# A change to a kernel

A Trainium2 kernel in raw Bass. Each change is traced through the code before it is run; then its result is given, and at the end why.

## The inputs

From the reference program:

~~~python
kernel_name = 'mk_hybrid_d1_jaxref_r8_484a71'
~~~

The reference program's inputs, by name, type and shape:

~~~text
L0_attn_a_x: float32 [4, 256, 512]
L0_attn_a_w_attn: float32 [1536, 512]
L0_attn_a_w_proj: float32 [512, 512]
L0_attn_a_adapter_wte: float32 [10, 512]
L0_attn_a_gating: float32 [1]
L0_attn_b_in_proj_w: float32 [18560, 512]
L0_attn_b_conv_w: float32 [10240, 1, 4]
L0_attn_b_conv_b: float32 [10240]
L0_attn_b_dt_bias: float32 [128]
L0_attn_b_A_log: float32 [128]
L0_attn_b_D: float32 [128]
L0_attn_b_norm_w: float32 [8192]
L0_attn_b_out_w: float32 [512, 8192]
L0_ffn_weight: float32 [512, 512]
L0_ffn_bias: float32 [512]
L0_ffn_centroids: float32 [64, 512]
L0_ffn_assignments: int32 [512]
~~~

## The kernel

This version passes the check below. Parts that the changes do not touch are left out, as marked.

~~~python
from contextlib import ExitStack
import numpy as np
import concourse.bass as bass
from concourse import mybir
F32 = mybir.dt.float32
F32R = mybir.dt.float32r
BF16 = mybir.dt.bfloat16
I32 = mybir.dt.int32
ALU = mybir.AluOpType
ACT = mybir.ActivationFunctionType
AX = mybir.AxisListType
P = 128
B, T, C = 4, 256, 512
ROWS = B * T
NT = ROWS // P
KT = C // P
EPS = 1e-5
MASKED = -1e30
HEADS, HD = 32, 16
# ... lines 20 to 23 left out
NCL = 64
# ... lines 25 to 27 left out
PAIRS = MH // 2 // MG
NXT = MH * MP // P
GHEADS = MH // MG
BLK = 3 * P
# ... lines 32 to 36 left out
def layernorm_stats(nc, dve, x, t, stats, mv, s, base):
    dve.bn_stats(stats[:, t, :], x[:, t, :]).then_inc(s["stat"], 1)
    dve.wait_ge(s["stat"], 2 * (base + t) + 1)
    dve.bn_aggr(mv[:, t, :], stats[:, t, :]).then_inc(s["stat"], 1)
def layernorm_rstd(pool, t, mv, mhalf, s, base):
    pool.wait_ge(s["stat"], 2 * (base + t + 1))
    pool.tensor_scalar(mv[:, t, 1:2], mv[:, t, 1:2], EPS, None, ALU.add).then_inc(s["veps"], 1)
    pool.wait_ge(s["veps"], base + t + 1)
    pool.tensor_tensor(mv[:, t, 1:2], mv[:, t, 1:2], mhalf[:, 0:1], ALU.pow).then_inc(s["rstd"], 1)
    pool.wait_ge(s["rstd"], base + t + 1)
# ... lines 47 to 49 left out
def build_layernorm(nc, sh, ctx, tag, bank0, n=NT, into=None, banks=2, xn=None):
    ln = Shared()
    ln.n = n
    ln.stats = ctx.enter_context(nc.sbuf_tensor(tag + "_stats", [P, NT, 6], F32))
    ln.mv = ctx.enter_context(nc.sbuf_tensor(tag + "_mv", [P, NT, 2], F32))
    ln.xn = xn
    if xn is None:
        ln.xn = ctx.enter_context(nc.sbuf_tensor(tag + "_xn", [P, 2, C], F32))
    ln.hi, ln.lo = into or [ctx.enter_context(nc.sbuf_tensor(tag + name, [P, KT, n * P], F32R))
                            for name in ("_xnT_hi", "_xnT_lo")]
    ln.bank0 = bank0
    ln.s = {k: sh.sem(f"{tag}_{k}") for k in ("stat", "veps", "rstd", "shift", "xn", "turned", "hi", "lo")}
# ... lines 62 to 70 left out
    def turn_pe(pe, t):
        pe.wait_ge(ln.s["xn"], t + 1)
        at_least(pe, ln.s["lo"], t + 1 - banks)
        for k in range(KT):
            last = pe.transpose(sh.ps[:, ln.bank0 + t % banks, k * P:(k + 1) * P],
                                ln.xn[:, t % 2, k * P:(k + 1) * P], sh.ident[:, :])
        last.then_inc(ln.s["turned"], 1)
    def place(t):
        return slice((t % ln.n) * P, (t % ln.n + 1) * P)
    def psum(t):
        return sh.ps[:, ln.bank0 + t % banks, :].rearrange("p (k c) -> p k c", k=KT)
    def hi_act(act, t):
        act.wait_ge(ln.s["turned"], t + 1)
        act.copy(ln.hi[:, :, place(t)], psum(t)).then_inc(ln.s["hi"], 1)
    def lo_dve(dve, t):
        dve.wait_ge(ln.s["hi"], t + 1)
        dve.tensor_tensor(ln.lo[:, :, place(t)], psum(t), ln.hi[:, :, place(t)].bitcast(F32),
                          ALU.subtract).then_inc(ln.s["lo"], 1)
    ln.stats_dve, ln.rstd_pool, ln.normalize_act = stats_dve, rstd_pool, normalize_act
    ln.turn_pe, ln.hi_act, ln.lo_dve, ln.place = turn_pe, hi_act, lo_dve, place
    return ln
def three_pass(pe, out, lhs, rhs, tiles=KT, fresh=True):
    for k in range(tiles):
        (lh, ll), (rh, rl) = lhs(k), rhs(k)
        pe.matmul(out, lh, rh, start=(fresh and k == 0), stop=False)
        pe.matmul(out, lh, rl, start=False, stop=False)
        last = pe.matmul(out, ll, rh, start=False, stop=(k == tiles - 1))
    return last
def build_attention(nc, sh, ins):
    with ExitStack() as ctx:
        def sb(name, shape, dt=F32):
            return ctx.enter_context(nc.sbuf_tensor("att_" + name, shape, dt))
        sem = lambda name: sh.sem("att_" + name)
        ps, x = sh.ps, sh.x
# ... lines 105 to 117 left out
        def isb(name, shape, dt=F32):
            return inner.enter_context(nc.sbuf_tensor("att_" + name, shape, dt))
        with inner:
# ... lines 121 to 134 left out
            made, misc = sem("made"), sem("misc_in")
# ... lines 136 to 139 left out
            turned, turn_out = sem("turned"), sem("turn_out")
# ... lines 141 to 155 left out
            def _(sp):
                def load_x(t):
                    sp.dma_start(x[:, t, :], ins["x"][t * P:(t + 1) * P, :]).then_inc(sh.x_arrived[t], 16)
# ... lines 159 to 183 left out
            def _(pool):
# ... lines 185 to 193 left out
                pool.memset(sh.mhalf[:, :], -0.5).then_inc(made, 1)
                pool.memset(sh.ident[:, :], 0.0).then_inc(made, 1)
                pool.memset(sh.zeros[:, :], 0.0).then_inc(made, 1)
                pool.wait_ge(made, 3)
                pool.affine_select(out=sh.ident[:, :], in_=sh.ident[:, :], compare_op=ALU.not_equal, fill=1.0,
                                   base=0, pattern=[[-1, P]], channel_multiplier=1).then_inc(made, 1)
# ... lines 200 to 207 left out
                for t in range(NT):
# ... lines 209 to 212 left out
                    if t == 0:
                        lo_split(8)
                        lo_split(10)
                        pool.affine_select(out=sh.mask_qk[:, :], in_=sh.zeros[:, :], compare_op=ALU.is_ge,
                                           fill=MASKED, base=0, pattern=[[-1, P]], channel_multiplier=1)\
                            .then_inc(made, 1)
                        pool.wait_ge(made, 4)
                        pool.tensor_copy(sh.ident16[:, :], sh.ident[:, :]).then_inc(made, 1)
# ... lines 221 to 234 left out
            def _(act):
                act.dma_start(cos[:, :, :], ins["cos"]).then_inc(misc, 16)
                act.dma_start(sin[:, :, :], ins["sin"]).then_inc(misc, 16)
                act.dma_start(gate[:, :], ins["gating"].partition_broadcast(P)).then_inc(misc, 16)
                def split_hi(n):
                    c, k = chunks[n]
                    act.wait_ge(w_in[n % NRAW], 16 * (n // NRAW + 1))
                    act.copy(wq_hi[:, c, k, :], wq_raw[:, n % NRAW, :]).then_inc(w_hi_done, 1)
# ... lines 243 to 247 left out
                def turn_to(dst, t, which, half):
                    act.wait_ge(turned, 4 * t + 2 * which + half + 1)
# ... lines 250 to 258 left out
                act.dma_start(pre_raw[:, :, 0:NPRE], ins["prefix_T"]).then_inc(misc, 16)
# ... lines 260 to 364 left out
            def _(pe):
# ... lines 366 to 373 left out
                def project(t, c, first, end):
# ... lines 375 to 377 left out
                    if first == 0:
                        if t == 0:
                            wait_lo(pe, KT * (c + 1))
# ... lines 381 to 386 left out
                        if c == 0:
                            pe.wait_ge(ln.s["lo"], t + 1)
# ... lines 389 to 392 left out
                def turn(t, which, half):
# ... lines 394 to 399 left out
                    last.then_inc(turned, 1)
                def scores(u):
                    b, hg = units[u]
                    if u == 0:
                        pe.wait_ge(made, 6)
# ... lines 405 to 427 left out
                pe.wait_ge(made, 4)
                ln.turn_pe(pe, 0)
                for t in range(NT):
# ... lines 431 to 439 left out
                    if t + 1 < NT:
                        ln.turn_pe(pe, t + 1)
# ... lines 442 to 469 left out
                for g in range(HG):
                    last = pe.transpose(ps[:, 0, g * NPRE:(g + 1) * NPRE], ak_rows[:, 4 * g:4 * g + 4, :],
                                        sh.ident[0:NPRE, 0:NPRE])
                last.then_inc(ad_turned, 1)
        probs = sb("probs", [P, 3, 4, BLK])
        yT = sb("yT", [P, 2, HG, T])
        w_raw = sb("wp_raw", [P, 2, C])
        w_hi, w_lo = sb("wp_hi", [P, KT, C], F32R), sb("wp_lo", [P, KT, C], F32R)
# ... lines 478 to 484 left out
        y_hi, y_lo = sb("y_hi", [P, 2, KT, P], F32R), sb("y_lo", [P, 2, KT, P], F32R)
        wp_in = [sem(f"wp_in{k}") for k in range(KT)]
# ... lines 487 to 521 left out
        def _(sp):
            for k in range(KT):
                at_least(sp, wp_lo, k - 1)
                sp.dma_start(w_raw[:, k % 2, :], ins["w_proj_T"][k * P:(k + 1) * P, :]).then_inc(wp_in[k], 16)
        @block.gpsimd
        def _(pool):
# ... lines 528 to 533 left out
            for i in range(NI):
                pool.wait_ge(exped, i + 1)
                for cols in (slice(0, P), slice(T, BLK)):
                    diag = probs[:, i % 3, :, cols]
                    last = pool.affine_select(out=diag, in_=diag, compare_op=ALU.is_ge, fill=0.0, base=0,
                                              pattern=[[0, 4], [1, P]], channel_multiplier=-1)
                last.then_inc(causal, 1)
                if i < KT:
                    split_w(i)
        @block.scalar
        def _(act):
            for i in range(n_steps):
                if i < NI:
                    act.wait_ge(scored2, i + 1)
                    at_least(act, pv, i - 2)
                    act.activation(probs[:, i % 3, :, :], ps[:, 0:4, 0:BLK], ACT.Exp).then_inc(exped, 1)
# ... lines 550 to 555 left out
        def _(dve):
            def bank(n):
                return ps[:, 6 + n % 2, :]
            def run(stage, t):
                n = first_use[(stage, t)]
                dve.wait_ge(aux, n + uses[stage])
                if stage == "m_turn":
                    cols = qT[:, :, t * P:(t + 1) * P]
                    dve.tensor_tensor(cols, cols, bank(n)[:, 0:P].unsqueeze(1).broadcast_to([P, HG, P]),
                                      ALU.add).then_inc(aux_free, 1)
                elif stage == "a_scores":
# ... lines 567 to 572 left out
                elif stage == "a_turn":
# ... lines 574 to 581 left out
                elif stage == "a_values":
# ... lines 583 to 586 left out
                elif stage == "y_turn":
                    half_of = [bank(n + half).rearrange("p (h c) -> p h c", c=SLOT) for half in range(2)]
                    hs = [slice(16 * half, 16 * half + 16) for half in range(2)]
# ... lines 590 to 600 left out
                elif stage == "y_turn2":
                    src = bank(n).rearrange("p (k c) -> p k c", k=KT)
# ... lines 603 to 606 left out
                elif stage == "project":
# ... lines 608 to 610 left out
            for i in range(n_steps):
# ... lines 612 to 615 left out
                if 0 <= j < NI:
                    dve.wait_ge(pv, j + 1)
                    dve.tensor_copy(yT[:, (j // HG) % 2, j % HG, :], ps[:, 4 + j % 2, 0:T]).then_inc(pv_out, 1)
# ... lines 619 to 621 left out
        def _(pe):
            def scores(i):
# ... lines 624 to 627 left out
                for s in range(4):
                    out, r = ps[:, s, :], slice(32 * s, 32 * s + 32)
                    pe.matmul(out[:, 0:T], kT[r, hg, b * T:b * T + P], qT[r, hg, b * T:(b + 1) * T],
                              start=True, stop=False, skip_group_check=True)
                    last = pe.matmul(out[:, T:BLK], kT[r, hg, b * T + P:(b + 1) * T], qT[r, hg, b * T + P:(b + 1) * T],
                              start=False, stop=True, skip_group_check=True)
                last.then_inc(scored2, 1)
            def values(i):
# ... lines 636 to 638 left out
                for s in range(4):
                    out, h = ps[32 * s:32 * s + 32, 4 + i % 2, 0:T], 4 * hg + s
                    pe.matmul(out, v[:, 2 * b, h, :], probs[:, i % 3, s, 0:T], start=True, stop=False)
                    last = pe.matmul(out[:, P:T], v[:, 2 * b + 1, h, :], probs[:, i % 3, s, T:BLK],
                                     start=False, stop=True)
                last.then_inc(pv, 1)
            def run(stage, t):
                n = first_use[(stage, t)]
                b, tb = t // 2, slice((t % 2) * P, (t % 2 + 1) * P)
                if stage == "a_turn":
                    pe.wait_ge(a_exp, t + 1)
                elif stage == "a_values":
                    pe.wait_ge(aux_free, first_use[("a_turn", t)] + 1)
                elif stage == "y_turn":
                    pe.wait_ge(pv_out, HG * (b + 1))
                elif stage == "y_turn2":
                    pe.wait_ge(y_ready, t + 1)
                elif stage == "project":
                    pe.wait_ge(wp_lo, KT)
                    pe.wait_ge(aux_free, first_use[("y_turn2", t)] + 1)
                for part in range(uses[stage]):
                    at_least(pe, aux_free, n + part - 1)
                    out = ps[:, 6 + (n + part) % 2, :]
                    if stage == "m_turn":
                        last = pe.transpose(out[:, 0:P], qmax[:, t, :], sh.ident[:, :])
                    elif stage == "a_scores":
# ... lines 665 to 667 left out
                    elif stage == "a_turn":
                        for g in range(PG):
                            last = pe.transpose(out[0:8 * NPRE, g * P:(g + 1) * P], ea[:, t % 2, 8 * g:8 * g + 8, :],
                                                sh.ident[:, :])
                    elif stage == "a_values":
# ... lines 673 to 675 left out
                    elif stage == "y_turn":
                        for g in range(4):
                            last = pe.transpose(out[:, g * P:(g + 1) * P], yT[:, b % 2, 4 * part + g, tb],
                                                sh.ident[:, :])
                    elif stage == "y_turn2":
                        for k in range(KT):
                            last = pe.transpose(out[:, k * P:(k + 1) * P], y[:, t % 2, 8 * k:8 * k + 8, :],
                                                sh.ident[:, :])
                    elif stage == "project":
                        last = three_pass(pe, out, lambda k: (y_hi[:, t % 2, k, :], y_lo[:, t % 2, k, :]),
# ... lines 686 to 698 left out
                    run(*job)
SOFT = 8
def ffn_parts(nc, sh, ctx, tag, m, ln, logit_banks, dense_banks):
    f = Shared()
# ... lines 703 to 709 stand in the diff
    LAST = 2 * SOFT + 2
    def half_of(h):
        return slice(4 * h, 4 * h + 4)
    def logits_of(h):
        return ps[:, logit_banks[h], 0:4 * NCL].rearrange("p (t c) -> p t c", c=NCL)
    def w_high(act, k):
        act.wait_ge(f.w_in, 16)
        act.copy(m.w_hi[:, k, :], m.w_raw[:, k, :]).then_inc(f.w_hi_done, 1)
    def w_low(engine, k):
# ... lines 719 to 733 stand in the diff
        three_pass(pe, bank, lambda k: (ln.hi[:, k, ln.place(t)], ln.lo[:, k, ln.place(t)]),
                   lambda k: (m.w_hi[:, k, :], m.w_lo[:, k, :]), fresh=False).then_inc(dense, 1)
    def turn_best(pe, h):
        pe.wait_ge(sm, SOFT * h + 6)
        pe.transpose(ps[0:NCL, ln.bank0, h * P:(h + 1) * P], m.best[:, h, :], sh.ident[:, :]).then_inc(best_T, 1)
    def spread_mask(pe):
        pe.wait_ge(sm, LAST)
        pe.matmul(ps[:, ln.bank0 + 1, :], m.chosen, sh.one_hot[:, :], start=True, stop=True).then_inc(mask_ps, 1)
    def exp_half(act, h):
        act.wait_ge(sm, SOFT * h + 2)
        act.activation(m.prob[:, half_of(h), :], m.prob[:, half_of(h), :], ACT.Exp, scale=1.0 / TEMPERATURE)\
           .then_inc(ex, 1)
    def wait_x(engine, t):
        engine.wait_ge(f.x_odd if t % 2 else f.x_even, t // 2 + 1)
    def add_part(engine, t):
        engine.wait_ge(dense_read, t + 1)
        engine.tensor_tensor(x[:, t, :], x[:, t, :], m.part[:, t % 4, :], ALU.add)\
# ... lines 751 to 757 stand in the diff
                          m.row[:, 0, rows].unsqueeze(2).broadcast_to([P, 4, NCL]), ALU.subtract).then_inc(sm, 1)
    def best_half(dve, h):
        rows, prob = half_of(h), m.prob[:, half_of(h), :]
        dve.wait_ge(ex, h + 1)
        dve.tensor_reduce(m.row[:, 1, rows], prob, AX.X, ALU.add).then_inc(sm, 1)
        dve.wait_ge(sm, SOFT * h + 3)
        dve.reciprocal(m.row[:, 2, rows], m.row[:, 1, rows]).then_inc(sm, 1)
        dve.wait_ge(sm, SOFT * h + 4)
        dve.tensor_tensor(prob, prob, m.row[:, 2, rows].unsqueeze(2).broadcast_to([P, 4, NCL]), ALU.mult)\
           .then_inc(sm, 1)
        dve.wait_ge(sm, SOFT * h + 5)
        dve.tensor_reduce(m.best[:, h, :], prob.rearrange("p t c -> p c t"), AX.X, ALU.max).then_inc(sm, 1)
        dve.tensor_reduce(m.row[:, 0, rows], prob, AX.X, ALU.max).then_inc(sm, 1)
        dve.wait_ge(sm, SOFT * h + 7)
        dve.tensor_scalar(m.row[:, 3, rows], m.row[:, 0, rows], THRESHOLD, None, ALU.is_gt).then_inc(sm, 1)
    def cluster_mask(dve):
        dve.wait_ge(best_T, 2)
        dve.tensor_reduce(m.best_c, ps[0:NCL, ln.bank0, 0:2 * P], AX.X, ALU.max).then_inc(sm, 1)
        dve.wait_ge(sm, LAST - 1)
        dve.tensor_scalar(m.chosen, sh.zeros[0:NCL, :], m.best_c[:, 0:1], THRESHOLD, ALU.add, ALU.is_gt)\
           .then_inc(sm, 1)
# ... lines 779 to 781 left out
    def take_dense(dve, t):
        dve.wait_ge(dense, t + 1)
        if t >= 4:
            wait_x(dve, t - 4)
        dve.scalar_tensor_tensor(out=m.part[:, t % 4, :], in0=ps[:, dense_banks[t % len(dense_banks)], :],
                                 scalar=m.row[:, 3, t:t + 1], in1=m.mask, op0=ALU.mult, op1=ALU.mult)\
           .then_inc(dense_read, 1)
    def rows_pool(pool):
# ... lines 790 to 814 stand in the diff
            ln.stats_dve(dve, t)
        for t in range(NT):
            if t + 3 < NT:
# ... lines 818 to 827 stand in the diff
        cluster_mask(dve)
        for t in range(NT):
            take_dense(dve, t)
            if t % 2:
                add_part(dve, t)
    def rows_act(act, between):
        ln.normalize_act(act, 0)
        for t in range(NT):
# ... lines 836 to 844 stand in the diff
    return f
def build_ffn(nc, sh, ins):
    with ExitStack() as ctx:
        def sb(name, shape, dt=F32):
            return ctx.enter_context(nc.sbuf_tensor("ffn1_" + name, shape, dt))
        sem = lambda name: sh.sem("ffn1_" + name)
        m = Shared()
        m.w_raw, m.w_hi, m.w_lo = sb("w_raw", [P, KT, C]), sb("w_hi", [P, KT, C], F32R), sb("w_lo", [P, KT, C], F32R)
        m.prob, m.row, m.best = sb("prob", [P, NT, NCL]), sb("row", [P, 4, NT]), sb("best", [P, 2, NCL])
        m.best_c, m.chosen = sb("best_c", [NCL, 1])[:, :], sb("chosen", [NCL, P], BF16)[:, :]
# ... lines 855 to 861 stand in the diff
        bias_in, bias_done = sem("bias_in"), sem("bias_done")
        ln = build_layernorm(nc, sh, ctx, "ffn1_ln", 6)
        f = ffn_parts(nc, sh, ctx, "ffn1", m, ln, (2, 1), (3, 4, 5, 0, 2))
# ... lines 865 to 876 stand in the diff
            pool.wait_ge(bias_done, 1)
            pool.tensor_copy(sh.two_ones[:, :], two_ones[:, :]).then_inc(bias_done, 1)
            for t in range(4):
                ln.rstd_pool(pool, t)
            pool.wait_ge(c_done, 1)
            pool.tensor_tensor(sh.c_lo[:, :, :], c_raw[:, :, :], sh.c_hi[:, :, :].bitcast(F32), ALU.subtract)\
# ... lines 883 to 890 left out
            pool.affine_select(out=bias[:, :], in_=bias_high[:, :].bitcast(F32), compare_op=ALU.is_ge, fill=0.0,
                               base=0, pattern=[[0, C]], channel_multiplier=-1).then_inc(bias_done, 1)
            ln.rstd_pool(pool, 5)
            pool.affine_select(out=bias_low[:, :], in_=bias_low[:, :], compare_op=ALU.is_ge, fill=0.0,
                               base=-1, pattern=[[0, C]], channel_multiplier=1).then_inc(bias_done, 1)
            pool.wait_ge(bias_done, 6)
            pool.tensor_tensor(sh.bias_parts[:, :], bias[:, :], bias_low[:, :], ALU.add).then_inc(bias_done, 1)
            ln.rstd_pool(pool, 6)
            f.w_low(pool, 0)
            ln.rstd_pool(pool, 7)
# ... lines 901 to 907 stand in the diff
                .then_inc(hot, 1)
            f.rows_pool(pool)
        @block.scalar
        def _(act):
            def between(t):
                if t == 0:
                    act.wait_ge(c_in, 16)
                    act.copy(sh.c_hi[:, :, :], c_raw[:, :, :]).then_inc(c_done, 1)
                if 2 <= t < 2 + KT:
                    f.w_high(act, t - 2)
            f.rows_act(act, between)
# ... lines 919 to 922 left out
        def _(pe):
            def before_mask():
                pe.wait_ge(hot, 2)
            def before_logits():
                pe.wait_ge(c_done, 2)
            def before_dense():
                pe.wait_ge(bias_done, 7)
            f.rows_pe(pe, (), before_logits, before_dense, before_mask)
# ... lines 931 to 949 left out
def build_mixer(nc, sh, ins, out):
    with ExitStack() as ctx:
        def sb(name, shape, dt=F32):
            return ctx.enter_context(nc.sbuf_tensor("mix_" + name, shape, dt))
        sem = lambda name: sh.sem("mix_" + name)
        ps, x = sh.ps, sh.x
        w_stream, wo_stream = ins["w_in_stream"], ins["w_out_T"]
        cum_rows = nc.dram_tensor("cum_rows", (MH, ROWS), F32, kind="Internal").ap()
        xnT_hi = sb("xnT_hi", [P, KT, ROWS], F32R)
        xnT_lo = sb("xnT_lo", [P, KT, ROWS], F32R)
# ... lines 960 to 964 left out
        w_raw = sb("w_raw", [P, RAW, KT * P])
        w_split = sb("w_split", [P, 2, 2, KT, P], F32R)
# ... lines 967 to 978 left out
        with ExitStack() as inner:
            def isb(name, shape, dt=F32):
                return inner.enter_context(nc.sbuf_tensor("mdt_" + name, shape, dt))
            ln = build_layernorm(nc, sh, inner, "mln", 6, into=(xnT_hi, xnT_lo))
            wd_raw, wd_hi, wd_lo = isb("dt_raw", [P, KT, P]), isb("dt_hi", [P, KT, P], F32R), isb("dt_lo", [P, KT, P], F32R)
            head = isb("head", [MH, 3])
            z, e, s1, w2, pl = (isb(n, [MH, ROWS]) for n in ("z", "e", "s1", "w2", "poly"))
            dt, da, cum, ones = (isb(n, [MH, ROWS]) for n in ("dt", "da", "cum", "ones"))
            made, w_in, c_in, w_done = sem("dt_made"), sem("dt_w_in"), sem("dt_c_in"), sem("dt_w_done")
            proj, step, ex, moved = sem("dt_proj"), sem("dt_step"), sem("dt_exp"), sem("dt_moved")
            turned = sem("dt_turned")
# ... lines 990 to 992 left out
            def _(sp):
                sp.dma_start(wd_raw[:, :, :].rearrange("p k c -> p (k c)"), w_stream[0, :, :]).then_inc(w_in, 16)
                sp.dma_start(head[:, 0:1], ins["dt_bias"].unsqueeze(1)).then_inc(c_in, 16)
                sp.dma_start(head[:, 1:2], ins["A_log"].unsqueeze(1)).then_inc(c_in, 16)
                sp.dma_start(consts[:, :, :], ins["consts"]).then_inc(c_in, 16)
                sp.dma_start(lead_w[:, :], ins["lead_w"]).then_inc(c_in, 16)
                sp.dma_start(norm_w[:, :, :], ins["norm_w"]).then_inc(c_in, 16)
                for n in range(1, RAW + 1):
                    sp.dma_start(w_raw[:, n % RAW, :], w_stream[n, :, :]).then_inc(w_arrived[n % RAW], 16)
                sp.wait_ge(c_in, 5 * 16)
# ... lines 1003 to 1006 left out
            def _(pool):
# ... lines 1008 to 1014 left out
                pool.memset(ones[:, :], 1.0).then_inc(made, 1)
# ... lines 1016 to 1018 left out
            def _(act):
                ln.normalize_act(act, 0)
                for t in range(NT):
# ... lines 1022 to 1024 left out
                    if t == 1:
                        act.wait_ge(w_in, 16)
                        act.copy(wd_hi[:, :, :], wd_raw[:, :, :]).then_inc(w_done, 1)
                act.wait_ge(c_in, 5 * 16)
                act.activation(head[:, 2:3], head[:, 1:2], ACT.Exp).then_inc(ex, 1)
                for half in range(2):
                    cols = slice(half * 512, (half + 1) * 512)
                    act.wait_ge(proj, half + 1)
                    act.activation(e[:, cols], ps[:, half, :], ACT.Abs, bias=head[:, 0:1]).then_inc(ex, 1)
                    act.activation(z[:, cols], ps[:, half, :], ACT.Relu, bias=head[:, 0:1]).then_inc(ex, 1)
                act.wait_ge(ex, 5)
                act.activation(e[:, :], e[:, :], ACT.Exp, scale=-1.0).then_inc(ex, 1)
            @block.vector
            def _(dve):
# ... lines 1039 to 1049 left out
                dve.wait_ge(ex, 6)
# ... lines 1051 to 1063 left out
                dve.wait_ge(made, 1)
                for b in range(B):
                    tb = slice(b * T, (b + 1) * T)
                    chained(dve.tensor_tensor_scan(cum[:, tb], ones[:, tb], da[:, tb], 0.0, ALU.mult, ALU.add))
                for n in range(4):
                    dve.wait_ge(turned, n + 1)
# ... lines 1070 to 1073 left out
            def _(pe):
                for t in range(NT):
                    ln.turn_pe(pe, t)
                pe.wait_ge(w_done, 2)
                for half in range(2):
                    pe.wait_ge(ln.s["lo"], 4 * half + 4)
                    cols = slice(half * 512, (half + 1) * 512)
                    three_pass(pe, ps[:, half, :], lambda k: (wd_hi[:, k, :], wd_lo[:, k, :]),
                               lambda k: (xnT_hi[:, k, cols], xnT_lo[:, k, cols])).then_inc(proj, 1)
                pe.wait_ge(ex, 5)
                for n in (1, 2):
                    pe.wait_ge(w_lo_done, n)
                    for half in range(2):
                        cols = slice(half * 512, (half + 1) * 512)
                        three_pass(pe, ps[:, 2 * n - 2 + half, :],
                                   lambda k: (w_hi[:, n % 2, k, :], w_lo[:, n % 2, k, :]),
                                   lambda k: (xnT_hi[:, k, cols], xnT_lo[:, k, cols])).then_inc(projected, 1)
                for n in range(4):
                    pe.wait_ge(step, STEPS)
                    src = (dt, cum)[n // 2]
                    for j in range(4):
                        t = 4 * (n % 2) + j
                        last = pe.transpose(ps[:, 4 + n, j * P:(j + 1) * P], src[:, t * P:(t + 1) * P],
                                            sh.ident[:, :])
                    last.then_inc(turned, 1)
# ... lines 1099 to 1103 left out
        bcT = sb("bcT", [P, 2, ROWS])
        bT, cT = bcT[:, 0, :], bcT[:, 1, :]
        spread = sb("spread", [P, 2, B, BLK])
        cb = sb("cb", [P, B, BLK])
        decay = sb("decay", [P, 2, B, BLK])
        xT = sb("xT", [P, 2, ROWS])
        x_dt = sb("x_dt", [P, NT, P])
        gated = sb("gated", [P, 2, ROWS])
        g_hi, g_lo = sb("g_hi", [P, 4, ROWS], F32R), sb("g_lo", [P, 4, ROWS], F32R)
        square = sb("square", [P, ROWS])
        squares = sb("squares", [P, ROWS])
# ... lines 1115 to 1120 left out
        spread_in = [sem(f"spread_in{a}") for a in range(2)]
# ... lines 1122 to 1131 left out
        m = Shared()
        m.w_raw = flat(bcT[:, :, :], "a t").rearrange("p (k c) -> p k c", c=C)
        m.w_hi = flat(g_hi[:, 0:2, :], "s t").rearrange("p (k c) -> p k c", c=C)
        m.w_lo = flat(w_split[:, :, :, :, :], "h s k c").rearrange("p (k c) -> p k c", c=C)
        m.prob = flat(cb[:, :, :], "b c")[:, 0:NT * NCL].rearrange("p (t c) -> p t c", c=NCL)
# ... lines 1137 to 1142 stand in the diff
        f = ffn_parts(nc, sh, ctx, "ffn2", m, ln, (2, 3), (4, 5, 6, 7, 2))
        block = ctx.enter_context(nc.Block())
        def n_product(g, item):
            return LEAD + len(NEXT) * g + NEXT.index(item)
        def n_conv(g, item):
            return LEAD - 2 + len(CONVS) * g + CONVS.index(item)
        def n_gate(g, k):
            return 1 + PAIRS * g + k - 1
        def bank_of(item):
            return 2 * (NEXT.index(item) % 2)
# ... lines 1153 to 1156 left out
        def n_aux(g, use):
            if isinstance(g, int) and g == 0:
                return LEAD_AUX + AUX_FIRST.index(use)
            return LEAD_AUX + len(AUX_FIRST) - len(AUX) + len(AUX) * g + AUX.index(use)
# ... lines 1161 to 1166 left out
        def aux_of(use):
            return aux_bank(AUX.index(use))
# ... lines 1169 to 1177 left out
        def _(sp):
# ... lines 1179 to 1182 left out
                at_least(sp, wo_lo_done, PAIRS * g + k - 1)
                sp.dma_start(wo_raw[:, k % 2, :], wo_stream[bass.ds(PAIRS * g + k, 1), :, :])\
                    .then_inc(wo_arrived[k % 2], 16)
            def load_spread(g, k, a):
                head = GHEADS * g + 2 * k + a
# ... lines 1188 to 1194 stand in the diff
                    load_spread(g, 0, 0)
                    load_spread(g, 0, 1)
                w = ahead(last)
                for k in range(PAIRS):
                    more = not (last and k == PAIRS - 1)
                    mine = w[2 * k:2 * k + 2]
                    if last and k == 4:
                        sp.wait_ge(aux, n_aux(g, ("cb", B - 1)) + 1)
                        sp.dma_start(m.w_raw, ins["w_ffn_T"].rearrange("(k p) n -> p k n", p=P)).then_inc(f.w_in, 16)
# ... lines 1204 to 1222 left out
        def _(pool):
            def split_w(n, at, uses):
# ... lines 1225 to 1228 left out
                one = ones1[:, 0:1].unsqueeze(2).broadcast_to([P, KT, P])
# ... lines 1230 to 1241 left out
            def gate_pair(g, k):
                pair = PAIRS * g + k
                for half in range(2):
                    cols = slice(half * 512, (half + 1) * 512)
                    pool.wait_ge(silu_g, 2 * pair + half + 1)
                    pool.wait_ge(y_skip, 2 * pair + half + 1)
                    pool.tensor_tensor(gated[:, k % 2, cols], xT[:, k % 2, cols], gated[:, k % 2, cols], ALU.mult)\
                        .then_inc(y_gated, 1)
                for half in range(2):
                    cols = slice(half * 512, (half + 1) * 512)
                    pool.wait_ge(g_hi_done, 2 * pair + half + 1)
                    pool.tensor_tensor(g_lo[:, k % 4, cols], gated[:, k % 2, cols],
                                       g_hi[:, k % 4, cols].bitcast(F32), ALU.subtract).then_inc(g_lo_done, 1)
# ... lines 1255 to 1257 left out
                    pool.tensor_tensor(squares[:, :], squares[:, :], square[:, :], ALU.add).then_inc(summed, 1)
            def group_rstd(g, at):
                pool.wait_ge(aux_free, at)
                pool.tensor_tensor(rstd[:, :], rstd[:, :], sh.mhalf[:, 0:1].broadcast_to([P, NT]), ALU.pow)\
# ... lines 1262 to 1276 stand in the diff
                    mine = w[2 * k:2 * k + 2]
                    for dg, j in mine[:1]:
                        split_ahead(g, dg, j)
                    if k:
                        add_square(g, k - 1)
                    elif not first:
                        add_square(g - 1, PAIRS - 1)
# ... lines 1284 to 1297 stand in the diff
                            f.w_low(pool, j)
                    gate_pair(g, k)
                    if more:
                        causal(g, k + 1, 1)
# ... lines 1302 to 1314 left out
        def _(act):
# ... lines 1316 to 1326 left out
            def cur_conv(item):
                c = CONVS.index(item)
                return cur[:, c * MK + MK - 1:c * MK + MK], cur[:, len(CONVS) * MK + c:len(CONVS) * MK + c + 1]
            def exps(g, k, a, batches):
# ... lines 1331 to 1334 left out
                for b in batches:
                    act.activation(decay[:, a, b, 0:T], spread[:, a, b, 0:T], ACT.Exp,
                                   bias=cur_ncum[:, 2 * b, hc:hc + 1])
                    last = act.activation(decay[:, a, b, T:BLK], spread[:, a, b, T:BLK], ACT.Exp,
# ... lines 1339 to 1350 left out
            def high(g, k, first):
                if not (first and k < 4):
                    act.wait_ge(aux, slots_free(g, k))
                for half in range(2):
                    cols = slice(half * 512, (half + 1) * 512)
                    act.wait_ge(y_gated, 2 * (PAIRS * g + k) + half + 1)
                    act.activation(g_hi[:, k % 4, cols], gated[:, k % 2, cols], ACT.Identity).then_inc(g_hi_done, 1)
# ... lines 1358 to 1368 left out
            def body(g, first, last):
                act.wait_ge(cur_ready, g + 1)
                for k in range(PAIRS):
                    has_next = not (last and k == PAIRS - 1)
                    buf = (k + 1) % 2
                    if has_next:
                        w, bias = cur_conv(("x", k + 1))
                        tap = lambda half: tap0(n_product(g, ("x", k + 1)), xT[:, buf, :], w, bias, half)
# ... lines 1377 to 1386 left out
                    elif not first:
# ... lines 1388 to 1390 left out
                    if has_next:
                        silu_conv(n_conv(g, ("x", k + 1)), xT[:, buf, :])
# ... lines 1393 to 1398 left out
                    if not has_next:
                        act.wait_ge(aux, n_aux(g, ("out", k, 3)) + 1)
                        for j in range(KT):
# ... lines 1402 to 1412 left out
            for n, dst in ((1, bT), (2, cT), (3, xT[:, 0, :])):
# ... lines 1414 to 1416 left out
            for n, dst in ((1, bT[:, :]), (2, cT[:, :]), (3, xT[:, 0, :])):
# ... lines 1418 to 1425 left out
        def _(dve):
            def conv_taps(n_cv, dst, w, half, bank=0):
                dve.wait_ge(tapped, 2 * n_cv + half + 1)
                d = dst[:, half * 512:(half + 1) * 512].rearrange("p (b t) -> p b t", t=T)
                src = ps[:, bank + half, :].rearrange("p (b t) -> p b t", t=T)
                for shift in range(1, MK):
                    done = 6 * n_cv + 3 * half + shift
                    if shift > 1:
                        dve.wait_ge(convolved, done - 1)
                    dve.scalar_tensor_tensor(out=d[:, :, shift:T], in0=src[:, :, 0:T - shift],
                                             scalar=w[:, MK - 1 - shift:MK - shift], in1=d[:, :, shift:T],
# ... lines 1437 to 1444 left out
            def cur_w(item):
                c = CONVS.index(item)
# ... lines 1447 to 1451 left out
            def take_cb(g, batches):
                for b in batches:
                    dve.wait_ge(aux, n_aux(g, ("cb", b)) + 1)
                    dve.tensor_copy(cb[:, b, :], aux_of(("cb", b))[:, 0:BLK]).then_inc(aux_free, 1)
# ... lines 1456 to 1482 left out
            def body(g, first, last):
# ... lines 1484 to 1491 left out
                for k in range(PAIRS):
# ... lines 1493 to 1502 left out
                    if has_next:
                        conv_taps(n_conv(g, ("x", k + 1)), xT[:, (k + 1) % 2, :], cur_w(("x", k + 1)), 0)
# ... lines 1505 to 1508 left out
                    if has_next:
                        conv_taps(n_conv(g, ("x", k + 1)), xT[:, (k + 1) % 2, :], cur_w(("x", k + 1)), 1)
# ... lines 1511 to 1518 left out
                    for half in range(2):
                        dve.wait_ge(y_done, 2 * pair + half + 1)
                        cols = slice(half * 512, (half + 1) * 512)
                        dve.scalar_tensor_tensor(out=xT[:, k % 2, cols], in0=xT[:, k % 2, cols],
# ... lines 1523 to 1530 left out
            for n, dst in ((1, bT), (2, cT), (3, xT[:, 0, :])):
# ... lines 1532 to 1551 left out
        def _(pe):
            readers = [("conv", 0), ("conv", 1)]
            def product(n, at, reader):
# ... lines 1555 to 1557 left out
                for half in range(2):
# ... lines 1559 to 1562 left out
                    cols = slice(half * 512, (half + 1) * 512)
                    three_pass(pe, ps[:, 2 * ((at + 1) % 2) + half, :],
                               lambda k: (w_hi[:, at % 2, k, :], w_lo[:, at % 2, k, :]),
                               lambda k: (xnT_hi[:, k, cols], xnT_lo[:, k, cols])).then_inc(projected, 1)
            def next_product(g, item):
                product(n_product(g, item), LEAD + NEXT.index(item),
                        ("gate", n_gate(g, item[1])) if item[0] == "g" else ("conv", n_conv(g, item)))
            def turn_x(uses, conv, buf):
                pe.wait_ge(silu_x, conv + 1)
                for half in range(2):
                    at_least(pe, aux_free, uses + half - 1)
                    for j in range(4):
                        t = 4 * half + j
                        last = pe.transpose(aux_bank(half)[:, j * P:(j + 1) * P], xT[:, buf, t * P:(t + 1) * P],
                                            sh.ident[:, :])
                    last.then_inc(aux, 1)
            def out_rows(uses, pairs, s0, t, wait):
# ... lines 1580 to 1583 left out
                cols = slice(t * P, (t + 1) * P)
                three_pass(pe, aux_bank(t), lambda s: (g_hi[:, s0 + s, cols], g_lo[:, s0 + s, cols]),
# ... lines 1586 to 1601 left out
            def y_of_pair(g, k, first):
# ... lines 1603 to 1606 left out
                for half in range(2):
                    for b in (2 * half, 2 * half + 1):
                        for a in range(2):
                            out = ps[64 * a:64 * a + 64, 4 + half, (b % 2) * T:(b % 2 + 1) * T]
                            m = decay[:, a, b, :]
                            pe.matmul(out, x_dt[:, 2 * b, 64 * a:64 * a + 64], m[:, 0:T], start=True, stop=False)
                            last = pe.matmul(out[:, P:T], x_dt[:, 2 * b + 1, 64 * a:64 * a + 64], m[:, T:BLK],
# ... lines 1614 to 1619 left out
            def b_dot_c(g):
                pe.wait_ge(silu_x, n_conv(g, CONVS[0]))
                for b in range(B):
                    at_least(pe, aux_free, n_aux(g, ("cb", b)) - 1)
                    out = aux_of(("cb", b))
                    t0 = b * T
                    pe.matmul(out[:, 0:T], bT[:, t0:t0 + P], cT[:, t0:t0 + T], start=True, stop=False,
                              skip_group_check=True)
                    pe.matmul(out[:, T:BLK], bT[:, t0 + P:t0 + T], cT[:, t0 + P:t0 + T], start=False, stop=True,
# ... lines 1629 to 1661 left out
            turn_x(0, 2, 0)
            over_groups(pe, body)
            for t in range(NT):
                if t == 4:
                    sum_squares(MG - 1, TAIL + 4)
# ... lines 1667 to 1673 stand in the diff
        sh.enter = ctx.enter_context
        sh.held = []
        def sem(name):
            sh.held.append(nc.alloc_semaphore(name=name))
            return sh.held[-1]
        sh.sem = sem
        sb = lambda name, shape, dt=F32: ctx.enter_context(nc.sbuf_tensor(name, shape, dt))
        sh.ps = ctx.enter_context(nc.psum_tensor("ps", [P, 8, 512], F32))
        sh.x = sb("x", [P, NT, C])
        sh.ident, sh.ident16 = sb("ident", [P, P]), sb("ident16", [P, P], BF16)
        sh.zeros = sb("zeros", [P, P], BF16)
        sh.mask_qk = sb("mask_qk", [P, P], BF16)
        sh.mhalf = sb("minus_half", [P, 1])
        sh.x_arrived = [sh.sem(f"x_arrived{t}") for t in range(NT)]
        def end_of_phase():
            nc.clear_and_free_semaphores(sh.held)
            sh.held = []
# ... lines 1691 to 1697 stand in the diff
        end_of_phase()
        build_mixer(nc, sh, ins, out)
        end_of_phase()
def rope_tables():
    theta = (1.0 / np.float32(10000.0) ** (np.arange(0, HD, 2, dtype=np.float32) / np.float32(HD))).astype(np.float32)
    angle = np.outer(np.arange(T, dtype=np.float32), theta).astype(np.float32)
    angle = np.concatenate([angle, angle], axis=-1)
    place = lambda a: np.ascontiguousarray(a.astype(np.float32).reshape(2, P, HD).transpose(1, 0, 2))
    return place(np.cos(angle)), place(np.sin(angle))
def mixer_arrays(a):
    tiles = a["L0_attn_b_in_proj_w"].reshape(-1, P, KT, P).transpose(0, 3, 2, 1)
# ... lines 1709 to 1716 left out
    for g in range(MG):
# ... lines 1718 to 1720 left out
        consts[g, :, len(CONVS) * (MK + 1):] = skip[g].T
    return {
        "w_in_stream": tiles[order].reshape(len(order), P, KT * P),
        "w_out_T": a["L0_attn_b_out_w"].T.reshape(NXT, P, C),
# ... lines 1725 to 1730 left out
def kernel(**inputs):
# ... lines 1732 to 1735 left out
    arrays = {
        "x": a["L0_attn_a_x"].reshape(ROWS, C),
        "w_attn_T": a["L0_attn_a_w_attn"].T,
        "w_proj_T": a["L0_attn_a_w_proj"].T,
        "prefix_T": a["L0_attn_a_adapter_wte"].T.reshape(KT, P, NPRE).transpose(1, 0, 2),
        "gating": a["L0_attn_a_gating"],
        "cos": cos, "sin": sin,
        "w_ffn_T": a["L0_ffn_weight"].T,
        "centroids_T": a["L0_ffn_centroids"].T.reshape(KT, P, NCL).transpose(1, 0, 2),
# ... lines 1745 to 1749 left out
    ins, given = {}, {}
    for name, v in arrays.items():
        v = np.ascontiguousarray(v)
        given["in_" + name] = v
        ins[name] = nc.dram_tensor("in_" + name, v.shape, mybir.dt.from_np(v.dtype), kind="ExternalInput").ap()
    out = nc.dram_tensor("out_rows", (ROWS, C), F32, kind="ExternalOutput").ap()
    build(nc, ins, out)
    r = run_bass_kernel_spmd(nc, [given], core_ids=[0])
    return r.results[0]["out_rows"].reshape(B, T, C)
~~~

## The check

Each version is built for the chip and then run in the instruction-level simulator with its race detector on. The run must end, and the outputs must be finite and agree with the reference within bounds. A version can fail by a data race, a semaphore race, a deadlock, NaN or inf, wrong values, a read of memory that it has not written, or a refusal by the build. The simulator fills memory that was never written with NaN and refuses most reads of bytes that still belong to an earlier tile.

## Change 1, to the kernel above

~~~diff
--- before.py
+++ after.py
@@ -703,7 +703,8 @@
     ps, x = sh.ps, sh.x
     sem = lambda name: sh.sem(f"{tag}_{name}")
     f.w_in, f.w_hi_done, f.w_lo_done = sem("w_in"), sem("w_hi_done"), sem("w_lo_done")
-    logits, sm, ex, best_T = sem("logits"), sem("softmax"), sem("exp"), sem("best_T")
+    logits, logits_out, turned = sem("logits"), sem("logits_out"), sem("logits_turned")
+    sm, ex, best_T = sem("softmax"), sem("exp"), sem("best_T")
     mask_ps, masked = sem("mask_ps"), sem("masked")
     dense, dense_read = sem("dense"), sem("dense_read")
     f.x_even, f.x_odd = sem("x_even"), sem("x_odd")
@@ -719,15 +720,26 @@
         engine.wait_ge(f.w_hi_done, k + 1)
         engine.tensor_tensor(m.w_lo[:, k, :], m.w_raw[:, k, :], m.w_hi[:, k, :].bitcast(F32), ALU.subtract)\
               .then_inc(f.w_lo_done, 1)
-    def row_logits(pe, t):
-        pe.wait_ge(ln.s["lo"], t + 1)
-        three_pass(pe, ps[:, logit_banks[t // 4], (t % 4) * NCL:(t % 4 + 1) * NCL],
-                   lambda k: (ln.hi[:, k, ln.place(t)], ln.lo[:, k, ln.place(t)]),
-                   lambda k: (sh.c_hi[:, k, :], sh.c_lo[:, k, :])).then_inc(logits, 1)
+    def half_logits(pe, h):
+        pe.wait_ge(ln.s["lo"], 4 * h + 4)
+        cols = slice(h * 512, (h + 1) * 512)
+        three_pass(pe, ps[:, logit_banks[h], :], lambda k: (sh.c_hi[:, k, :], sh.c_lo[:, k, :]),
+                   lambda k: (ln.hi[:, k, cols], ln.lo[:, k, cols])).then_inc(logits, 1)
+    def copy_logits(act, h):
+        act.wait_ge(logits, h + 1)
+        act.copy(m.logits_T[:, h * 512:(h + 1) * 512], ps[0:NCL, logit_banks[h], :]).then_inc(logits_out, 1)
+    def turn_logits(pe, h):
+        pe.wait_ge(logits_out, h + 1)
+        for j in range(4):
+            t = 4 * h + j
+            last = pe.transpose(ps[:, logit_banks[h], j * NCL:(j + 1) * NCL], m.logits_T[:, t * P:(t + 1) * P],
+                                sh.ident[0:NCL, 0:NCL])
+        last.then_inc(turned, 1)
     def dense_rows(pe, t, before_dense):
         if t == 0:
             pe.wait_ge(f.w_lo_done, KT)
             before_dense()
+        pe.wait_ge(ln.s["lo"], t + 1)
         at_least(pe, dense_read, t - len(dense_banks) + 1)
         bank = ps[:, dense_banks[t % len(dense_banks)], :]
         pe.matmul(bank, sh.two_ones[:, :], sh.bias_parts[:, :], start=True, stop=False)
@@ -751,7 +763,7 @@
               .then_inc(f.x_odd if t % 2 else f.x_even, 1)
     def centre_half(dve, h):
         rows = half_of(h)
-        dve.wait_ge(logits, 4 * h + 4)
+        dve.wait_ge(turned, h + 1)
         dve.tensor_reduce(m.row[:, 0, rows], logits_of(h), AX.X, ALU.max).then_inc(sm, 1)
         dve.wait_ge(sm, SOFT * h + 1)
         dve.tensor_tensor(m.prob[:, rows, :], logits_of(h),
@@ -790,25 +802,34 @@
         for t in range(0, NT, 2):
             add_part(pool, t)
     def rows_pe(pe, early, before_logits, before_dense, before_mask):
+        def dense(t):
+            if t < NT:
+                dense_rows(pe, t, before_dense)
+        done = 0
         ln.turn_pe(pe, 0)
-        for t in range(NT):
-            if t + 1 < NT:
-                ln.turn_pe(pe, t + 1)
-            if t == 0:
+        for t in range(1, NT):
+            ln.turn_pe(pe, t)
+            if t == 5:
                 before_logits()
-            row_logits(pe, t)
-            if t in early:
-                dense_rows(pe, early.index(t), before_dense)
-            if t == NT - 1:
-                turn_best(pe, 0)
-        n = len(early)
-        for t in range(n, NT):
-            dense_rows(pe, t, before_dense)
-            if t == n + 1:
-                turn_best(pe, 1)
-            if t == n + 2 - (n > 2):
-                before_mask()
-                spread_mask(pe)
+                half_logits(pe, 0)
+            elif t in early:
+                dense(done)
+                done += 1
+            if t == 6:
+                turn_logits(pe, 0)
+        half_logits(pe, 1)
+        dense(done)
+        turn_logits(pe, 1)
+        turn_best(pe, 0)
+        dense(done + 1)
+        dense(done + 2)
+        turn_best(pe, 1)
+        if done < 2:
+            dense(done + 3)
+        before_mask()
+        spread_mask(pe)
+        for t in range(done + 3 + (done < 2), NT):
+            dense(t)
     def rows_dve(dve, row_of_x, before_mask):
         for t in range(3):
             row_of_x(t)
@@ -818,10 +839,8 @@
                 row_of_x(t + 3)
                 ln.stats_dve(dve, t + 3)
             ln.lo_dve(dve, t)
-            if t == 5:
-                centre_half(dve, 0)
-            if t == 6:
-                best_half(dve, 0)
+        centre_half(dve, 0)
+        best_half(dve, 0)
         centre_half(dve, 1)
         best_half(dve, 1)
         before_mask()
@@ -836,9 +855,11 @@
             if t + 1 < NT:
                 ln.normalize_act(act, t + 1)
             ln.hi_act(act, t)
+            between(t)
             if t == 6:
-                exp_half(act, 0)
-            between(t)
+                copy_logits(act, 0)
+        exp_half(act, 0)
+        copy_logits(act, 1)
         exp_half(act, 1)
     f.w_high, f.w_low, f.wait_x = w_high, w_low, wait_x
     f.rows_pool, f.rows_pe, f.rows_dve, f.rows_act = rows_pool, rows_pe, rows_dve, rows_act
@@ -855,7 +876,8 @@
         m.mask, m.part = sb("mask", [P, C])[:, :], sb("part", [P, 4, C])
         bias, bias_low = sb("bias", [2, C]), sb("bias_low", [2, C])
         bias_high, two_ones = sb("bias_high", [2, C], F32R), sb("two_ones", [2, P])
-        c_raw = sb("c_raw", [P, KT, NCL])
+        c_raw = sb("c_raw", [P, KT, P])
+        m.logits_T = sb("logits_T", [NCL, ROWS])
         assigned, assigned_f = sb("assigned", [NCL, C], I32), sb("assigned_f", [NCL, C])
         cluster_id = sb("cluster_id", [NCL, 1])
         c_in, misc, made, c_done, hot = sem("c_in"), sem("misc_in"), sem("made"), sem("c_done"), sem("hot")
@@ -865,12 +887,14 @@
         block = ctx.enter_context(nc.Block())
         @block.sync
         def _(sp):
-            sp.dma_start(c_raw[:, :, :], ins["centroids_T"]).then_inc(c_in, 16)
+            sp.wait_ge(made, 1)
+            sp.dma_start(c_raw[:, :, 0:NCL], ins["centroids_T"]).then_inc(c_in, 16)
             sp.dma_start(bias[:, :], ins["ffn_bias"].partition_broadcast(2)).then_inc(bias_in, 16)
             sp.dma_start(m.w_raw[:, :, :], ins["w_ffn_T"].rearrange("(k p) n -> p k n", p=P)).then_inc(f.w_in, 16)
             sp.dma_start(assigned[:, :], ins["assignments"].partition_broadcast(NCL)).then_inc(misc, 16)
         @block.gpsimd
         def _(pool):
+            pool.memset(c_raw[:, :, :], 0.0).then_inc(made, 1)
             pool.iota(cluster_id[:, :], pattern=[[0, 1]], base=0, channel_multiplier=1,
                       allow_small_or_imprecise_dtypes=True).then_inc(made, 1)
             pool.memset(two_ones[:, :], 1.0).then_inc(bias_done, 1)
@@ -901,7 +925,7 @@
             for k in range(1, KT):
                 f.w_low(pool, k)
             pool.wait_ge(misc, 16)
-            pool.wait_ge(made, 1)
+            pool.wait_ge(made, 2)
             pool.tensor_copy(assigned_f[:, :], assigned[:, :]).then_inc(hot, 1)
             pool.wait_ge(hot, 1)
             pool.tensor_scalar(sh.one_hot[:, :], assigned_f[:, :], cluster_id[:, 0:1], None, ALU.is_equal)\
@@ -1137,6 +1161,7 @@
         m.row, m.best = sb("ffn_row", [P, 4, NT]), sb("ffn_best", [P, 2, NCL])
         m.best_c, m.chosen = sb("ffn_best_c", [NCL, 1])[:, :], sb("ffn_chosen", [NCL, P], BF16)[:, :]
         m.mask = xT[:, 0, 0:C]
+        m.logits_T = xT[0:NCL, 1, :]
         m.part = flat(gated[:, :, :], "s t").rearrange("p (s c) -> p s c", c=C)
         ln = build_layernorm(nc, sh, ctx, "ffn2_ln", 0, into=(xnT_hi, xnT_lo),
                              xn=square[:, :].rearrange("p (s c) -> p s c", c=C))
@@ -1188,7 +1213,6 @@
                 at_least(sp, exped, head - 1)
                 row = cum_rows[bass.ds(head, 1), :].broadcast_to([P, ROWS]).rearrange("p (b t) -> p b t", t=T)
                 sp.dma_start(spread[:, a, :, 0:T], row).then_inc(spread_in[a], 16)
-                sp.dma_start(spread[:, a, :, T:BLK], row[:, :, P:T]).then_inc(spread_in[a], 16)
             def body(g, first, last):
                 if first:
                     load_wo(g, 0)
@@ -1262,15 +1286,15 @@
                     .then_inc(rstd_done, 1)
             def causal(g, k, a):
                 for b in range(B):
-                    diag = spread[:, a, b, :].rearrange("p (i c) -> p i c", c=P)[:, 0::2, :]
-                    last = pool.affine_select(out=diag, in_=diag, compare_op=ALU.is_ge, fill=MASKED, base=0,
-                                              pattern=[[0, 2], [1, P]], channel_multiplier=-1)
+                    blocks = spread[:, a, b, :].rearrange("p (i c) -> p i c", c=P)
+                    last = pool.affine_select(out=blocks[:, 0::2, :], in_=blocks[:, 0:2, :], compare_op=ALU.is_ge,
+                                              fill=MASKED, base=0, pattern=[[0, 2], [1, P]], channel_multiplier=-1)
                 last.then_inc(selected, 1)
             def body(g, first, last):
                 w = ahead(last)
                 if first:
                     for a in range(2):
-                        pool.wait_ge(spread_in[a], 32)
+                        pool.wait_ge(spread_in[a], 16)
                         causal(g, 0, a)
                 for k in range(PAIRS):
                     more = not (last and k == PAIRS - 1)
@@ -1284,14 +1308,14 @@
                     if k == 1 and not first:
                         group_rstd(g - 1, n_aux(g, ("var", 1)) + 1)
                     if more:
-                        pool.wait_ge(spread_in[0], 32 * (PAIRS * g + k + 2))
+                        pool.wait_ge(spread_in[0], 16 * (PAIRS * g + k + 2))
                     wo_low(g, k)
                     if more:
                         causal(g, k + 1, 0)
                     for dg, j in mine[1:]:
                         split_ahead(g, dg, j)
                     if more:
-                        pool.wait_ge(spread_in[1], 32 * (PAIRS * g + k + 2))
+                        pool.wait_ge(spread_in[1], 16 * (PAIRS * g + k + 2))
                     else:
                         pool.wait_ge(projected, 2 * (N_PRODUCTS - 1))
                         for j in range(KT):
@@ -1667,7 +1691,7 @@
                 out_rows(TAIL + t + 2 * (t // 4), PAIRS * MG, 2, t, t % 4 == 0)
             pe.wait_ge(silu_g, 2 * PAIRS * MG)
             pe.wait_ge(y_skip, 2 * PAIRS * MG)
-            f.rows_pe(pe, (2, 4, 6), lambda: None, lambda: None, lambda: None)
+            f.rows_pe(pe, (1, 2, 3, 6), lambda: None, lambda: None, lambda: None)
 def build(nc, ins, out):
     with ExitStack() as ctx:
         sh = Shared()
@@ -1691,7 +1715,7 @@
             nc.all_engine_barrier()
         build_attention(nc, sh, ins)
         end_of_phase()
-        sh.c_hi, sh.c_lo = sb("c_hi", [P, KT, NCL], F32R), sb("c_lo", [P, KT, NCL], F32R)
+        sh.c_hi, sh.c_lo = sb("c_hi", [P, KT, P], F32R), sb("c_lo", [P, KT, P], F32R)
         sh.one_hot = sb("one_hot", [NCL, C], BF16)
         sh.bias_parts, sh.two_ones = sb("bias_parts", [2, C], F32R), sb("two_ones", [2, P], F32R)
         build_ffn(nc, sh, ins)
~~~

### Trace

1. Hunks in order.
 - Semaphores `logits_out` and `logits_turned` are added.
 - `row_logits` becomes `half_logits` / `copy_logits` / `turn_logits`, using `logit_banks[h]`, `m.logits_T`, and 128-wide `c_hi`/`c_lo`. `dense_rows` gains a wait on `lo`.
 - `centre_half` waits on `turned`.
 - `rows_pe` is reordered. `rows_dve` and `rows_act` move the softmax halves.
 - ffn1: `c_raw` is widened and zeroed, `logits_T` is added, and the `made` counts shift by one.
 - Mixer: `m.logits_T = xT[0:NCL, 1, :]`. The second `spread` DMA is removed, `causal` reads block 1 into block 2, and `spread_in` counts 16 instead of 32.
 - ffn2 `early` goes from `(2, 4, 6)` to `(1, 2, 3, 6)`.
 - `c_hi`/`c_lo` become `[P, KT, P]`.

2. Shapes of the transposed logits. The stationary operand `sh.c_hi[:, k, :]` is 128x128 and the moving operand `ln.hi[:, k, cols]` is 128x512, so the output is [128, 512] fp32, one 2 KiB bank. The copy takes partitions 0:64 into [64, 512]. Each transpose turns [64, 128] into [128, 64] against `ident[0:NCL, 0:NCL]`, and four of them fill columns 0:256. That is the layout `logits_of` reads, `[:, 0:4 * NCL]`. Values and layout agree.

3. Does `turn_logits(h)` overwrite the bank while ACT still reads it? It opens with `pe.wait_ge(logits_out, h + 1)`, which the ACT copy increments. Closed.

4. Are the padded centroids initialised? The Pool `memset(c_raw)` increments `made` before `iota` does, and sp waits for `made` 1 before the DMA into `0:NCL`. Memset is the earlier instruction on the same Pool queue, and each core runs its share in order, so `iota` cannot finish on all cores before it. `c_hi` copies all 128 columns after `c_in`. The later wait `made` 2 covers both increments. Closed.

5. `causal`: the three blocks are columns 0:128, 128:256 and 256:384. The removed DMA put `row[:, :, P:T]` into block 2, and block 1 holds those same columns. Output blocks 0 and 2 take input blocks 0 and 1, so the values match. One DMA of 16 per load gives 16*(PAIRS*g+k+2) at the same places. `load_spread` still waits on `exped` before refilling, and Pool writes block 2 only after that DMA. Closed.

6. ffn1 `rows_pe`, `early=()`, done = 0. `half_logits(0)` comes at t=5 and `turn_logits(0)` at t=6. Then `half_logits(1)`, `dense(0)` in bank 3, `turn_logits(1)`, `turn_best(0)`, `dense(1)` and `dense(2)` in banks 4 and 5, `turn_best(1)`, `dense(3)` in bank 0, the mask, then `dense(4)` in bank 2. Bank 2 is logit bank 0, but `turn_best(0)` has waited for `sm` 6, past the reads of `centre_half(0)`. `dense(5)` needs `dense_read` 1, and by then the mask has been issued. On ACT, `copy_logits(0)` waits for `logits` 1, which PE issues after `turn_pe(5)`; no cycle. The local name `dense` inside `rows_pe` shadows only there, and `dense_rows` still sees the semaphore. ffn1 closes.

7. ffn2 `rows_pe`, `early=(1, 2, 3, 6)`, with `dense_banks` (4, 5, 6, 7, 2) and `logit_banks` (2, 3). By hand:
 - t=1: `dense(0)` in bank 4.
 - t=2: `dense(1)` in bank 5.
 - t=3: `dense(2)` in bank 6.
 - t=5: `half_logits(0)` in bank 2.
 - t=6: `dense(3)` in bank 7, done = 4, `turn_logits(0)` in bank 2.
 - After the loop: `half_logits(1)` in bank 3, `dense(4)` in bank 2, `turn_logits(1)`, `turn_best(0)`, `dense(5)`, `dense(6)`, `turn_best(1)`.

8. Is `dense(2)` ordered after the last reader of bank 6? Before `f.rows_pe`, PE issued `out_rows` for eight rows into `aux_bank(t)`. The printed uses give banks 0-3 to products and 4-5 to y, which leaves 6 and 7 for aux; the definition of `aux_bank` is left out. On DVE, `row_of_x(0..2)` runs first, then at step t comes `row_of_x(t + 3)` before `lo_dve(t)`. The body of `row_of_x` is left out, but it seems to be the consumer handed in for those rows. `dense(2)` waits for `lo` 3, and `turn_pe(3)` for `xn` 4 and `lo` 2. `lo` 3 proves `row_of_x(5)` only; `row_of_x(6)` and `(7)` run at DVE steps 3 and 4, after that increment. Whichever of the two sits in bank 6 appears unread. The old order put `dense(2)` at t=6, after `turn_pe(7)` and its `xn` 8. A conflict on bank 6 is therefore likely, subject to the omitted lines.

9. Is `dense(4)` in bank 2 ordered after `centre_half(0)`? This rests on printed lines alone. `centre_half` reads bank 2 by `tensor_reduce(..., logits_of(h), ...)` and again in the subtraction, on DVE, after `lo_dve(7)` and `turned` 1. The PE path to `dense(4)` waits for `logits_out` 1, `lo` 8 and `at_least(pe, dense_read, 4 - 5 + 1)`, which is 0. None is incremented after `centre_half(0)`; the first PE wait on `sm` is in `turn_best(0)`, which comes later. The matmul with `start=True` overwrites bank 2 with nothing ordering it after the DVE reads. The Trainium skill's PSUM page says TensorE writing a bank while VectorE reads it is a collision that hardware neither stalls nor arbitrates. `half_logits(1)` in between only makes the overlap less probable; it is no order. This is a data race.

10. `dense(5)`: `at_least(pe, dense_read, 5 - 5 + 1)` needs `dense_read` 1. That comes from `take_dense(0)`, after `cluster_mask` and its `dve.wait_ge(best_T, 2)`. The second `best_T` increment is `turn_best(1)`, later on the same PE queue. PE would wait for ever. The old order had `dense(3)` and `dense(4)` and then the mask before `dense(5)`, so five banks sufficed.

11. `m.logits_T` over `xT[:, 1]`: PE waits for the last `y_skip`, and the gated product passes through `y_gated`, `g_hi` and `out_rows` before `xn`, `lo` and `logits`. ACT writes it after `logits` 1, so the gate read is over. Closed.

12. Ranking. The bank 2 race at `dense(4)`, and the probable one on bank 6 at `dense(2)`, are both reached before PE arrives at `dense(5)`, where the hang is certain if the run gets there. With the race detector on, unordered PE writes against DVE reads of PSUM should be reported first. The forecast is a data race, with deadlock as the alternative should the detector miss them.

Verdict before the run: it fails with a data race (chance of passing: 3 in 100).

### Result

The version failed with a data race.

~~~text
PsumBankConflict: PSUM bank conflict (core 0): PE WRITE(ps) and the earlier DVE READ(ps) both use PSUM bank 2, partitions 0-31, and nothing orders them: the earlier instruction is DVE instruction #1694 and engine PE is only synchronized with DVE instructions through #1693.
Prior Instruction I-9262 : DVE TensorReduce wait:S[ffn2_logits_turned]>=1 out=[dt.float32@mix_ffn_row_set:[[32, 128], [1, 4]]] in=[dt.float32@ps_set+1024:[[4096, 128], [64, 4], [1, 64]]] op=AluOpType.max axis=AxisListType.X  update:S[ffn2_softmax]++1
Current Instruction I-12715 :  PE Matmult wait:S[ffn2_ln_lo]>=5 out=[dt.float32@ps_set+1024:[[4096, 128], [1, 512]]] in=[dt.float32r@bias_parts_set:[[512, 2], [1, 512]], dt.float32r@two_ones_set:[[128, 2], [1, 128]]] start_tensor_calc=True stop_tensor_calc=False tile_size=(32, 128) tile_position=(0, 0) 
~~~

## Trying a fix

Step 9 found it: PE's `ffn2_ln_lo` >= 5 marks `dense(4)`, offset 1024 is bank 2, and DVE #1694 is the maximum in `centre_half(0)`. The four entries of `early` set it off. Two entries put `dense(4)` behind `turn_best(0)`, and also end step 10's deadlock.

~~~diff
--- before.py
+++ after.py
@@ -1692,5 +1692,5 @@
             pe.wait_ge(silu_g, 2 * PAIRS * MG)
             pe.wait_ge(y_skip, 2 * PAIRS * MG)
-            f.rows_pe(pe, (1, 2, 3, 6), lambda: None, lambda: None, lambda: None)
+            f.rows_pe(pe, (1, 2), lambda: None, lambda: None, lambda: None)
 def build(nc, ins, out):
     with ExitStack() as ctx:
~~~

With `done` 2, `dense(4)` follows the wait for `sm` 6, which comes after both bank 2 reads. The mask is then issued before `dense(5)` needs `dense_read` 1. `dense(2)` moves behind `lo` 8, so step 8's doubt about bank 6 ends as well. No count or space total changes. What remains is a fault in the ffn2 tail that the stopped run never reached; the printed waits there close, so a pass is likely. Chance of passing: 88 in 100.

The patched version passed the check.

The run confirms that two early trips order `dense(4)` after both bank 2 reads and let the ffn2 tail finish; the patched version was not run on a chip. The patch cures the fault. It gives up the early places of `dense(2)` and `dense(3)`, at t = 3 and t = 6. Step 8's doubt about bank 6 rested on left-out lines. No other printed place needs mending.

## Why change 1 failed

The rule comes from the message and the Trainium skill's PSUM page: two engines on one bank and quadrant must be ordered. Before the change, `turn_best(pe, 0)` at `t == NT - 1` gave that order, ahead of the old `dense_rows` for t = 4. A chip would be harmed if the accesses met, by `PSUM_COLLISION` and wrong reads, or if the write came first, by logits overwritten before DVE reads them (not run).

The trace in hindsight. The forecast before the first run was right. Step 9 decided it: its waits (`logits_out` 1, `lo` 8, `dense_read` 0) recount correctly.

Step 8's "A conflict on bank 6 is therefore likely" rested on the left-out `row_of_x` and `aux_bank`. The result does not bear it out: `row_of_x(6)` and `(7)` come before `centre_half(0)` on DVE, `dense(2)` comes before `dense(4)` on PE, and no bank 6 conflict was reported before this one. Step 12 repeats it as "the probable one on bank 6".

Step 10's deadlock holds in the code, but the run stopped before it: `dense(5)` needs `dense_read` 1 before `turn_best(1)` is issued. The patched version lacks it; there `dense(5)` follows `spread_mask`.

To carry over. When a change moves matmuls earlier in a queue that cycles through PSUM banks, recount which bank each trip takes and find what orders it after the last access of another engine to that bank and quadrant, read or write, including accesses from another stage. Check also that no trip needs a bank release that depends on an instruction later in the same queue.
